# A change to a kernel

A Trainium2 kernel in raw Bass. Each change is traced through the code before it is run; then its result is given, and at the end why.

## The kernel

This version passes the check below.

~~~python
from contextlib import ExitStack
import numpy as np
import concourse.bass as bass
from concourse import mybir
F32 = mybir.dt.float32
F32R = mybir.dt.float32r
I16 = mybir.dt.int16
I32 = mybir.dt.int32
ALU = mybir.AluOpType
ACT = mybir.ActivationFunctionType
P = 128
BATCH = 512
D = 128
TABLES = 26
SLOTS = TABLES + 1
SLOT_PITCH = 32
HID1, HID2 = 512, 256
TILES = BATCH // P
EARLY, LATE = 8, 4
RESIDENT = EARLY + LATE
GATHERED = TABLES - RESIDENT
COLUMNS = LATE + GATHERED
FIRST_SLOT = 1 + EARLY
FIRST_GROUPS = [(0, 4), (4, 4), (8, 4), (12, 4), (16, 2)]
LATER_GROUPS = [(4, 4), (8, 4), (12, 3), (15, 2), (17, 1)]
NG = 5
T_BANKS = 3
PAIRS = [(r, r + 1) for r in range(0, RESIDENT, 2)]
EARLY_PAIRS = EARLY // 2
RAW_PAIRS = 3
SPLIT_PAIRS = 2
MASKS = 6
AHEAD = 3
QUADS = 4
MATMULS = P // QUADS
HALF = (SLOTS - 1) // 2
ROW_PITCH = 40
K_ROWS = 9
K_PAIRS = K_ROWS * HALF
K_TILES = SLOTS // K_ROWS
EARLY_GROUPS = [[0], [1], [2, 3], []]
SPREAD = 6
MASKS_AHEAD = 3
WARM_UP, WARM_KEEP = 2, 4
KNOWN_ON_DVE = 6
B1, B2, W3, ROW_ID = 0, HID1 // P, HID1 // P + HID2 // P, HID1 // P + 2 * (HID2 // P)
W1D, W1P, W2, W_END = 0, 2 * HID1, (2 + K_TILES) * HID1, (2 + K_TILES) * HID1 + (HID1 // P) * HID2
def build(nc, dense_t, ids, spread_ids, other_ids, early, late, gathered, weights, columns, out):
    n_rows = [a.shape[1] // (2 * D) for a in early for _ in range(2)] + [t.shape[0] // P for t in late]
    assert all(n_rows[a] == n_rows[b] for a, b in PAIRS)
    kinds = sorted(set(n_rows))
    row_id = {n: ROW_ID + sum(kinds[:i]) for i, n in enumerate(kinds)}
    most = max(n_rows)
    first_step = [sum(n_rows[a] for a, _ in PAIRS[:b]) for b in range(len(PAIRS) + 1)]
    single = n_rows[0]
    assert AHEAD <= single and 2 * MASKS > single
    def masks_to(step):
        return step + min(step, single)
    with ExitStack() as ctx:
        def sb(name, shape, dt=F32):
            return ctx.enter_context(nc.sbuf_tensor(name, shape, dt))
        def sem(name):
            return ctx.enter_context(nc.semaphore(name))
        ids_sb = sb("ids_sb", [P, ids.shape[1]], I32)
        emb = sb("emb", [P, COLUMNS + GATHERED, D])
        ident = sb("ident", [P, P])
        table = sb("table", [P, RAW_PAIRS, 2 * most * D])
        high = sb("high", [P, SPLIT_PAIRS, 2 * most * D], F32R)
        low = sb("low", [P, SPLIT_PAIRS, 2 * most * D], F32R)
        ids_h = sb("ids_h", [P, RESIDENT, BATCH], I16)
        id_rows = sb("id_rows", [SPREAD, BATCH], I16)
        id_exact = sb("id_exact", [SPREAD, BATCH], F32R)
        row_of = sb("row_of", [SPREAD, SPREAD, P], F32R)
        mask = sb("mask", [P, MASKS, 2, BATCH], F32R)
        known = sb("known", [D, 1 + RESIDENT, BATCH])
        xT = sb("xT", [D, MATMULS, QUADS, SLOT_PITCH])
        inter_s = sb("inter_s", [P, SLOTS * (ROW_PITCH + 1) + 1])
        pairs_s = sb("pairs_s", [P, K_TILES, K_PAIRS])
        pairs = sb("pairs", [P, K_TILES, P])
        w_sb = sb("w_sb", [P, W_END])
        w1_sum = sb("w1_sum", [P, HID1])
        col_sb = sb("col_sb", [P, columns.shape[1]])
        h1 = sb("h1", [P, HID1 // P, P])
        h2 = sb("h2", [P, HID2 // P, P])
        table_load = sb("table_load", [1, 2])
        y_row = sb("y_row", [1, BATCH])
        prod = ctx.enter_context(nc.psum_tensor("prod", [P, MATMULS, SLOT_PITCH], F32))
        half_bank = [prod[:, h * MATMULS // 2:(h + 1) * MATMULS // 2, :].rearrange("p j g -> p (j g)")
                     for h in range(2)]
        bank = [ctx.enter_context(nc.psum_tensor(f"bank{i}", [P, 512], F32)) for i in range(6)]
        l1_bank = [bank[0], bank[1]]
        pt_bank = [bank[2], half_bank[0], half_bank[1]]
        y_bank = bank[2]
        t_bank = [bank[3], bank[4], bank[5]]
        l2_bank = half_bank
        id_bank = l1_bank + t_bank + [y_bank]
        look_banks = [l1_bank, half_bank, l1_bank, half_bank, [t_bank[0], t_bank[2]], half_bank]
        s_ids = sem("s_ids")
        s_spread_ids = sem("s_spread_ids")
        s_other_ids = sem("s_other_ids")
        s_id_exact = sem("s_id_exact")
        s_row_of = sem("s_row_of")
        s_spread = sem("s_spread")
        s_ids_h = sem("s_ids_h")
        s_table = [sem(f"s_table{i}") for i in range(1 + len(PAIRS))]
        s_dense = sem("s_dense")
        s_w = sem("s_w")
        s_col = sem("s_col")
        s_gather_first = [sem(f"s_gather_first{g}") for g in range(NG)]
        s_gather = [[sem(f"s_gather{i}_{g}") for g in range(NG)] for i in range(2)]
        s_first = sem("s_first")
        s_zero = sem("s_zero")
        s_ident = sem("s_ident")
        s_w1sum = sem("s_w1sum")
        s_mask = sem("s_mask")
        s_used = sem("s_used")
        s_high = sem("s_high")
        s_low = sem("s_low")
        s_known = sem("s_known")
        s_ready_act = sem("s_ready_act")
        s_ready_dve = sem("s_ready_dve")
        s_tr = sem("s_tr")
        s_pack = [sem(f"s_pack{g}") for g in range(NG)]
        s_prod = sem("s_prod")
        s_blk = sem("s_blk")
        s_wrap = sem("s_wrap")
        s_pick = [sem(f"s_pick{k}") for k in range(K_TILES)]
        s_ptr = sem("s_ptr")
        s_pair = [sem(f"s_pair{k}") for k in range(K_TILES)]
        s_l1 = sem("s_l1")
        s_h1_act = sem("s_h1_act")
        s_h1_dve = sem("s_h1_dve")
        s_l2 = sem("s_l2")
        s_h2_act = sem("s_h2_act")
        s_h2_dve = sem("s_h2_dve")
        s_l3 = sem("s_l3")
        s_y = sem("s_y")
        s_out = sem("s_out")
        blocks = inter_s[:, 0:SLOTS * ROW_PITCH].rearrange("s (g f) -> s g f", f=ROW_PITCH)
        def part_of(part, slots, r):
            n = n_rows[r] * D
            return part[:, r // 2 % slots, r % 2 * n:(r % 2 + 1) * n]
        def raw(r):
            return part_of(table, RAW_PAIRS, r)
        def split(part, r):
            return part_of(part, SPLIT_PAIRS, r)
        def samples(b):
            return slice(0 if b < EARLY_PAIRS else P, BATCH)
        def looked(r):
            n = BATCH - samples(r // 2).start
            return look_banks[r // 2][r % 2][:, 0:n]
        def made(step, b):
            return mask[:, step % MASKS, :, samples(b)]
        def made_single(r, k):
            i = r * single + k
            return mask[:, i // 2 % MASKS, i % 2, :]
        def partners(k):
            first = (ROW_PITCH + 1) * K_ROWS * k + 1
            rows = inter_s[:, first:first + K_ROWS * (ROW_PITCH + 1)]
            return rows.rearrange("s (g f) -> s g f", g=K_ROWS)[:, :, 0:HALF]
        def picked(k):
            return pairs_s[:, k, :].rearrange("s (g f) -> s g f", g=K_ROWS)
        def slots(first, n):
            return xT[:, :, :, first:first + n].rearrange("d j q f -> d q j f")
        def group_bank(g):
            return t_bank[g % T_BANKS]
        def groups(t):
            return LATER_GROUPS if t else FIRST_GROUPS
        def pack(t, g):
            first, n = groups(t)[g]
            return (slots(FIRST_SLOT + first, n),
                    group_bank(g)[:, 0:n * P].rearrange("d (f q j) -> d q j f", f=n, q=QUADS))
        def pack_known(t, first, n):
            return (slots(first, n), known[:, first:first + n, t * P:(t + 1) * P].rearrange(
                "d f (q j) -> d q j f", q=QUADS))
        def pack_looked(r):
            return (slots(1 + r, 1), looked(r)[:, 0:P].rearrange("d (f q j) -> d q j f", f=1, q=QUADS))
        def keep_looked(r):
            return known[:, 1 + r, samples(r // 2)], looked(r)
        def rows(t, c):
            return emb[:, c if t % 2 == 0 else COLUMNS - LATE + c, :]
        def w1_pairs(k):
            return w_sb[0:K_PAIRS, W1P + k * HID1:W1P + (k + 1) * HID1]
        block = ctx.enter_context(nc.Block())
        @block.sync
        def _(sp):
            sp.dma_start(ids_sb[:], ids).then_inc(s_ids, 16)
            n = single * D
            for r in range(2):
                sp.dma_start(raw(r), early[0][:, r * n:(r + 1) * n]).then_inc(s_table[r], 16)
            for b in range(1, EARLY_PAIRS):
                if b == RAW_PAIRS:
                    sp.dma_start(ids_h[:, SPREAD:, :], other_ids.partition_broadcast(P)).then_inc(s_other_ids, 16)
                    sp.dma_start(known[:, 0, :], dense_t).then_inc(s_dense, 16)
                    sp.wait_ge(s_low, 2)
                sp.dma_start(table[:, b % RAW_PAIRS, 0:2 * n_rows[2 * b] * D], early[b]).then_inc(s_table[1 + b], 16)
            sp.dma_start(w_sb[:], weights).then_inc(s_w, 16)
            for r in range(EARLY, RESIDENT):
                sp.wait_ge(s_low, 2 * (r // 2 - RAW_PAIRS) + 2)
                sp.dma_start(raw(r), late[r - EARLY].rearrange("(p k) d -> p (k d)", p=P)
                             ).then_inc(s_table[1 + r // 2], 16)
            sp.wait_ge(s_y, 1 + TILES)
            sp.dma_start(out.rearrange("b o -> o b"), y_row[:]).then_inc(s_out, 16)
            sp.wait_ge(s_out, 16)
        @block.gpsimd
        def _(pool):
            nc.gpsimd.memset(ident[:], 0.0).then_inc(s_zero, 1)
            pool.wait_ge(s_zero, 1)
            nc.gpsimd.affine_select(out=ident[:], in_=ident[:], compare_op=ALU.not_equal, fill=1.0, base=0,
                                    pattern=[[-1, P]], channel_multiplier=1).then_inc(s_ident, 1)
            pool.wait_ge(s_ids, 16)
            for t in range(TILES):
                column = COLUMNS + (t - 1) * GATHERED - LATE if t else 0
                for g, (first, n) in enumerate(groups(t)):
                    if t >= 2:
                        turned = [h for h, (c, m) in enumerate(groups(t - 2)) if c < first + n]
                        pool.wait_ge(s_tr, NG * (t - 2) + turned[-1] + 1)
                    for c in range(first, first + n):
                        nc.gpsimd.indirect_dma_start(
                            out=rows(t, c), out_offset=None, in_=gathered[c],
                            in_offset=bass.IndirectOffsetOnAxis(ap=ids_sb[:, column + c:column + c + 1], axis=0),
                        ).then_inc(s_gather[t % 2][g] if t else s_gather_first[g], 16)
        @block.tensor
        def _(pe):
            def look_up_first():
                for r in range(2):
                    pe.wait_ge(s_high, r + 1)
                    for k in range(single):
                        pe.wait_ge(s_mask, r * single + k + 1)
                        nc.tensor.matmul(looked(r), split(high, r)[:, k * D:(k + 1) * D], made_single(r, k),
                                         start=(k == 0), stop=False)
                        if k == AHEAD - 1:
                            pe.wait_ge(s_low, r + 1)
                        for i in range(0 if k == AHEAD - 1 else k, k + 1) if k >= AHEAD - 1 else ():
                            nc.tensor.matmul(looked(r), split(low, r)[:, i * D:(i + 1) * D], made_single(r, i),
                                             start=False, stop=(i == single - 1)).then_inc(s_used, 1)
            def look_up(b):
                n = n_rows[2 * b]
                for k in range(n):
                    step = first_step[b] + k
                    pe.wait_ge(s_mask, masks_to(step + 1))
                    if k == 0:
                        pe.wait_ge(s_high, 2 * b + 2)
                    for r in PAIRS[b]:
                        for part in (high, low):
                            if k == 0 and part is low:
                                pe.wait_ge(s_low, r + 1)
                            mm = nc.tensor.matmul(looked(r), split(part, r)[:, k * D:(k + 1) * D],
                                                  made(step, b)[:, r % 2, :],
                                                  start=(k == 0 and part is high),
                                                  stop=(k == n - 1 and part is low))
                    mm.then_inc(s_used, 1)
            def turn(t, g):
                first, n = groups(t)[g]
                for i in range(n):
                    mm = nc.tensor.transpose(group_bank(g)[:, i * P:(i + 1) * P], rows(t, first + i), ident[:])
                mm.then_inc(s_tr, 1)
            def turn_first(g):
                if g >= T_BANKS:
                    pe.wait_ge(s_pack[g - T_BANKS], 1)
                pe.wait_ge(s_gather_first[g], 16 * FIRST_GROUPS[g][1])
                turn(0, g)
            def turn_next(p, some):
                def bank_free(g):
                    if g >= T_BANKS:
                        pe.wait_ge(s_pack[g - T_BANKS], p + 1)
                with nc.tensor.If(p == 2):
                    for g in some:
                        bank_free(g)
                        pe.wait_ge(s_gather[0][g], 16 * LATER_GROUPS[g][1])
                        turn(2, g)
                with nc.tensor.Else():
                    with nc.tensor.If(p < TILES):
                        for g in some:
                            bank_free(g)
                            pe.wait_ge(s_gather[1][g], (p + 1) * (8 * LATER_GROUPS[g][1]))
                            turn(1, g)
            def layer1(n, weights, x, last):
                return nc.tensor.matmul(l1_bank[n // 2][:, (n % 2) * P:(n % 2 + 1) * P],
                                        weights[:, n * P:(n + 1) * P], x,
                                        start=(weights is w1_sum and n % 2 == 0), stop=last,
                                        skip_group_check=True)
            def dense_part(samples):
                for n in range(HID1 // P):
                    layer1(n, w1_sum, known[:, 0, samples], False)
            def keep_busy(n):
                for _ in range(n):
                    nc.tensor.matmul(half_bank[1][:, 0:P], ident[:], ident[:], start=True, stop=True)
            pe.wait_ge(s_ident, 1)
            keep_busy(WARM_UP)
            pe.wait_ge(s_row_of, 1)
            pe.wait_ge(s_id_exact, 1)
            for r in range(SPREAD):
                nc.tensor.matmul(id_bank[r][:], row_of[:, r, :], id_exact[:], start=True, stop=True
                                 ).then_inc(s_spread, 1)
            keep_busy(WARM_KEEP)
            look_up_first()
            pe.wait_ge(s_ids_h, SPREAD)
            for b in range(EARLY_PAIRS):
                if b >= 2:
                    pe.wait_ge(s_known, 2 * b - 2)
                if b >= 1:
                    look_up(b)
                for g in EARLY_GROUPS[b]:
                    turn_first(g)
            pe.wait_ge(s_known, 6)
            pe.wait_ge(s_w1sum, 1)
            dense_part(slice(0, P))
            turn_first(NG - 1)
            with nc.tensor.Fori(1, TILES + 1) as p:
                pe.wait_ge(s_ready_act, p)
                pe.wait_ge(s_ready_dve, p)
                for i in range(MATMULS):
                    for q in range(QUADS):
                        x = xT[:, i, q, 0:SLOTS]
                        mm = nc.tensor.matmul(prod[SLOT_PITCH * q:SLOT_PITCH * q + SLOTS, i, 0:SLOTS], x, x,
                                              start=True, stop=True)
                mm.then_inc(s_prod, 1)
                turn_next(p, (0, 1))
                for k in range(K_TILES):
                    pe.wait_ge(s_pick[k], p)
                    if k == 0:
                        pe.wait_ge(s_y, p)
                    nc.tensor.transpose(pt_bank[k][0:K_PAIRS, 0:P], pairs_s[:, k, :],
                                        ident[:]).then_inc(s_ptr, 1)
                pe.wait_ge(s_pair[0], p)
                for n in range(HID1 // P):
                    layer1(n, w1_pairs(0), pairs[0:K_PAIRS, 0, :], False)
                for n in range(HID1 // P):
                    for k in range(1, K_TILES):
                        if n == 0:
                            pe.wait_ge(s_pair[k], p)
                        mm = layer1(n, w1_pairs(k), pairs[0:K_PAIRS, k, :], k == K_TILES - 1)
                    if n % 2:
                        mm.then_inc(s_l1, 1)
                turn_next(p, (2, 3))
                for half in range(2):
                    pe.wait_ge((s_h1_act, s_h1_dve)[half], p)
                    for m in range(HID2 // P):
                        for c in (2 * half, 2 * half + 1):
                            first = W2 + c * HID2 + m * P
                            mm = nc.tensor.matmul(l2_bank[m][:, 0:P], w_sb[:, first:first + P], h1[:, c, :],
                                                  start=(c == 0), stop=(c == HID1 // P - 1))
                        if half == 1:
                            mm.then_inc(s_l2, 1)
                with nc.tensor.If(p < TILES):
                    dense_part(bass.ds((p % TILES) * P, P))
                turn_next(p, (4,))
                with nc.tensor.If(p == 1):
                    pe.wait_ge(s_pack[2], 2)
                    pe.wait_ge(s_pack[3], 2)
                    pe.wait_ge(s_h2_act, 1)
                    pe.wait_ge(s_h2_dve, 1)
                    for b in range(EARLY_PAIRS, len(PAIRS)):
                        look_up(b)
                    pe.wait_ge(s_known, 8)
                for m in range(HID2 // P):
                    pe.wait_ge((s_h2_act, s_h2_dve)[m], p)
                    mm = nc.tensor.matmul(y_bank[0:1, 0:P], col_sb[:, W3 + m:W3 + m + 1],
                                          h2[:, m, :], start=(m == 0), stop=(m == HID2 // P - 1))
                mm.then_inc(s_l3, 1)
        @block.vector
        def _(dve):
            def pack_group(t, g):
                dve.wait_ge(s_tr, t * NG + g + 1)
                nc.vector.tensor_copy(*pack(t, g)).then_inc(s_ready_dve if g == 4 and t != 1 else s_pack[g], 1)
            def mask_first(r, k):
                i = r * single + k
                if i >= 2 * MASKS:
                    dve.wait_ge(s_used, i - 2 * MASKS + 1)
                row = row_id[single] + k
                nc.vector.tensor_scalar(made_single(r, k), ids_h[:, r, :], col_sb[:, row:row + 1], None,
                                        ALU.is_equal).then_inc(s_mask, 1)
            def make_mask(b, k):
                step = first_step[b] + k
                if step >= MASKS:
                    dve.wait_ge(s_used, masks_to(step - MASKS + 1))
                row = row_id[n_rows[2 * b]] + k
                nc.vector.tensor_scalar(made(step, b), ids_h[:, 2 * b:2 * b + 2, samples(b)],
                                        col_sb[:, row:row + 1], None, ALU.is_equal).then_inc(s_mask, 1)
            def lower_part(r):
                b = r // 2
                if b >= SPLIT_PAIRS:
                    dve.wait_ge(s_used, masks_to(first_step[b - SPLIT_PAIRS + 1]))
                dve.wait_ge(s_high, r + 1)
                nc.vector.tensor_tensor(split(low, r), raw(r), split(high, r).bitcast(F32),
                                        ALU.subtract).then_inc(s_low, 1)
            def take_and_keep_last(b):
                dve.wait_ge(s_used, masks_to(first_step[b + 1]))
                nc.vector.tensor_copy(*pack_looked(2 * b))
                kept = nc.vector.tensor_copy(*keep_looked(2 * b))
                if b >= EARLY_PAIRS:
                    kept.then_inc(s_ready_dve, 1)
            nc.vector.memset(table_load[:], 0.0).then_inc(s_first, 1)
            dve.wait_ge(s_ident, 1)
            nc.vector.tensor_copy(row_of[:], ident[0:SPREAD, 0:SPREAD].unsqueeze(2).to_broadcast([SPREAD, SPREAD, P])
                                  ).then_inc(s_row_of, 1)
            dve.wait_ge(s_spread_ids, 16)
            nc.vector.tensor_copy(id_exact[:], id_rows[:]).then_inc(s_id_exact, 1)
            dve.wait_ge(s_col, 16)
            for r in range(2):
                dve.wait_ge(s_ids_h, r + 1)
                for k in range(single):
                    mask_first(r, k)
                    if k == AHEAD - 1:
                        lower_part(r)
            for b in range(1, EARLY_PAIRS):
                if 2 * b < SPREAD:
                    dve.wait_ge(s_ids_h, 2 * b + 2)
                else:
                    dve.wait_ge(s_other_ids, 16)
                    dve.wait_ge(s_w, 16)
                    nc.vector.tensor_tensor(w1_sum[:], w_sb[:, W1D:W1D + HID1], w_sb[:, W1D + HID1:W1D + 2 * HID1],
                                            ALU.add).then_inc(s_w1sum, 1)
                for k in range(n_rows[2 * b]):
                    make_mask(b, k)
                    if k in (0, 1):
                        lower_part(2 * b + k)
            late_masks = [(b, k) for b in range(EARLY_PAIRS, len(PAIRS)) for k in range(n_rows[2 * b])]
            lower_part(EARLY)
            lower_part(EARLY + 1)
            for b, k in late_masks[:MASKS_AHEAD]:
                make_mask(b, k)
            take_and_keep_last(EARLY_PAIRS - 1)
            pack_group(0, 4)
            for t in range(TILES):
                more = t + 1 < TILES
                dve.wait_ge(s_prod, t + 1)
                if t >= 1:
                    dve.wait_ge(s_pick[1], t)
                for rows in (slice(0, K_ROWS), slice(K_ROWS, SLOTS)):
                    nc.vector.transpose(blocks[:, rows, 0:MATMULS],
                                        prod[:, :, rows].rearrange("p j g -> p g j")).then_inc(s_blk, 1)
                dve.wait_ge(s_blk, 2 * t + 2)
                nc.vector.tensor_copy(blocks[:, SLOTS - HALF:SLOTS, SLOTS:SLOTS + HALF],
                                      blocks[:, SLOTS - HALF:SLOTS, 0:HALF]).then_inc(s_wrap, 1)
                dve.wait_ge(s_wrap, t + 1)
                nc.vector.tensor_copy(picked(2), partners(2)).then_inc(s_pick[2], 1)
                if more:
                    pack_group(t + 1, 0)
                dve.wait_ge(s_ptr, t * K_TILES + 3)
                nc.vector.tensor_copy(pairs[0:K_PAIRS, 2, :], pt_bank[2][0:K_PAIRS, 0:P]).then_inc(s_pair[2], 1)
                if t == 0:
                    lower_part(EARLY + 2)
                elif more:
                    nc.vector.tensor_copy(*pack_known(t + 1, 0, KNOWN_ON_DVE))
                dve.wait_ge(s_l1, t * 2 + 2)
                for n in (2, 3):
                    h = nc.vector.tensor_scalar(h1[:, n, :], l1_bank[1][:, (n - 2) * P:(n - 1) * P],
                                                col_sb[:, B1 + n:B1 + n + 1], 0.0, ALU.add, ALU.max)
                h.then_inc(s_h1_dve, 1)
                if more:
                    pack_group(t + 1, 2)
                dve.wait_ge(s_l2, t * 2 + 2)
                nc.vector.tensor_scalar(h2[:, 1, :], l2_bank[1][:, 0:P], col_sb[:, B2 + 1:B2 + 2], 0.0,
                                        ALU.add, ALU.max).then_inc(s_h2_dve, 1)
                if more:
                    pack_group(t + 1, 4)
                if t == 0:
                    for i, (b, k) in enumerate(late_masks[MASKS_AHEAD:]):
                        make_mask(b, k)
                        if i == 2:
                            lower_part(EARLY + 3)
                    take_and_keep_last(len(PAIRS) - 1)
        @block.scalar
        def _(act):
            def pack_group(t, g):
                act.wait_ge(s_tr, t * NG + g + 1)
                nc.scalar.copy(*pack(t, g)).then_inc(s_ready_act if g == 3 and t >= 2 else s_pack[g], 1)
            def keep(b):
                act.wait_ge(s_used, masks_to(first_step[b + 1]))
                for r in PAIRS[b]:
                    nc.scalar.copy(*keep_looked(r)).then_inc(s_known, 1)
            def take_and_keep_last(b):
                act.wait_ge(s_used, masks_to(first_step[b + 1]))
                nc.scalar.copy(*pack_looked(2 * b + 1))
                nc.scalar.copy(*keep_looked(2 * b + 1)).then_inc(s_ready_act, 1)
            def upper_parts(b):
                if b >= SPLIT_PAIRS:
                    act.wait_ge(s_used, masks_to(first_step[b - SPLIT_PAIRS + 1]))
                for r in PAIRS[b]:
                    if b == 0:
                        act.wait_ge(s_table[r], 16)
                    else:
                        act.wait_ge(s_table[1 + b], 16 if b < EARLY_PAIRS else 32)
                    nc.scalar.copy(split(high, r), raw(r)).then_inc(s_high, 1)
            def spread_row(r):
                act.wait_ge(s_spread, r + 1)
                nc.scalar.copy(ids_h[:, r, :], id_bank[r][:]).then_inc(s_ids_h, 1)
            act.dma_start(col_sb[:], columns).then_inc(s_col, 16)
            act.dma_start(id_rows[:], spread_ids).then_inc(s_spread_ids, 16)
            act.wait_ge(s_first, 1)
            nc.scalar.activation(table_load[0:1, 1:2], table_load[0:1, 0:1], ACT.Relu).then_inc(s_y, 1)
            act.wait_ge(s_col, 16)
            for r in range(2):
                spread_row(r)
            upper_parts(0)
            for r in range(2, SPREAD):
                spread_row(r)
            upper_parts(1)
            keep(0)
            upper_parts(2)
            pack_group(0, 0)
            keep(1)
            upper_parts(3)
            pack_group(0, 1)
            keep(2)
            upper_parts(4)
            pack_group(0, 2)
            pack_group(0, 3)
            act.wait_ge(s_dense, 16)
            act.wait_ge(s_known, 6)
            nc.scalar.copy(*pack_known(0, 0, 1 + EARLY - 2))
            take_and_keep_last(EARLY_PAIRS - 1)
            upper_parts(5)
            for t in range(TILES):
                more = t + 1 < TILES
                for k in (0, 1):
                    if k == 0:
                        act.wait_ge(s_blk, 2 * t + 1)
                    else:
                        act.wait_ge(s_wrap, t + 1)
                    nc.scalar.copy(picked(k), partners(k)).then_inc(s_pick[k], 1)
                for k in (0, 1):
                    act.wait_ge(s_ptr, t * K_TILES + k + 1)
                    nc.scalar.copy(pairs[0:K_PAIRS, k, :], pt_bank[k][0:K_PAIRS, 0:P]).then_inc(s_pair[k], 1)
                if more:
                    pack_group(t + 1, 1)
                if t == 0:
                    act.wait_ge(s_ready_dve, 1)
                    nc.scalar.copy(*pack_known(1, 0, EARLY - 2))
                elif more:
                    nc.scalar.copy(*pack_known(t + 1, KNOWN_ON_DVE, 1 + RESIDENT - KNOWN_ON_DVE))
                act.wait_ge(s_l1, t * 2 + 1)
                for n in (0, 1):
                    h = nc.scalar.activation(h1[:, n, :], l1_bank[0][:, n * P:(n + 1) * P], ACT.Relu,
                                             bias=col_sb[:, B1 + n:B1 + n + 1])
                h.then_inc(s_h1_act, 1)
                if more:
                    pack_group(t + 1, 3)
                act.wait_ge(s_l2, t * 2 + 1)
                nc.scalar.activation(h2[:, 0, :], l2_bank[0][:, 0:P], ACT.Relu,
                                     bias=col_sb[:, B2:B2 + 1]).then_inc(s_h2_act, 1)
                if t == 0:
                    nc.scalar.copy(*pack_known(1, EARLY - 2, 3))
                    keep(EARLY_PAIRS)
                    act.wait_ge(s_known, 8)
                    nc.scalar.copy(*pack_known(1, 1 + EARLY, LATE - 2))
                    take_and_keep_last(len(PAIRS) - 1)
                act.wait_ge(s_l3, t + 1)
                nc.scalar.copy(y_row[0:1, t * P:(t + 1) * P], y_bank[0:1, 0:P]).then_inc(s_y, 1)
def kernel(**inputs):
    import concourse.bacc as bacc
    from concourse.bass_utils import run_bass_kernel_spmd
    tables = [np.asarray(inputs[f"tbl_{f}"]) for f in range(TABLES)]
    by_size = sorted(range(TABLES), key=lambda f: tables[f].shape[0])
    small = by_size[:RESIDENT]
    large = sorted(by_size[RESIDENT:])
    feature = [0] + [f + 1 for f in small + large]
    def padded(a, rows):
        return np.pad(a, ((0, rows - a.shape[0]), (0, 0)))
    per_part = {f: -(-tables[f].shape[0] // P) for f in small}
    resident = {f: padded(tables[f], P * per_part[f]) for f in small}
    row_of = {}
    for a in range(SLOTS):
        for b in range(a + 1, SLOTS):
            row_of[a, b] = D + len(row_of)
    order = []
    for g in range(SLOTS):
        for k in range(1, HALF + 1):
            a, b = feature[g], feature[(g + k) % SLOTS]
            order.append(row_of[min(a, b), max(a, b)])
    w1 = np.asarray(inputs["W_top1"])
    w2 = np.asarray(inputs["W_top2"])
    pair_rows = w1[order].reshape(K_TILES, K_PAIRS, HID1)
    ids = np.asarray(inputs["ids"])
    per_tile = ids.reshape(TILES, P, TABLES)
    columns = [np.asarray(inputs[name]).reshape(-1, P).T for name in ("b_top1", "b_top2", "W_top3")]
    row_id = [np.arange(P * n, dtype=np.float32).reshape(P, n) for n in sorted(set(per_part.values()))]
    arrays = {
        "dense_t": np.asarray(inputs["r_dense_features"]).T,
        "ids": np.concatenate([per_tile[0][:, small[EARLY:] + large]] + [per_tile[t][:, large] for t in range(1, TILES)],
                              axis=1),
        "spread_ids": ids[:, small[:SPREAD]].T.astype(np.int16),
        "other_ids": ids[:, small[SPREAD:]].T.astype(np.int16),
        **{f"early{b}": np.concatenate([resident[f].reshape(P, -1) for f in small[2 * b:2 * b + 2]], axis=1)
           for b in range(EARLY_PAIRS)},
        **{f"late{i}": resident[f] for i, f in enumerate(small[EARLY:])},
        **{f"tbl_{f}": tables[f] for f in large},
        "weights": np.concatenate([w1[:D], w1[w1.shape[0] - D:]] + [padded(k, P) for k in pair_rows]
                                  + list(w2.reshape(-1, P, HID2)), axis=1),
        "columns": np.concatenate(columns + row_id, axis=1),
    }
    nc = bacc.Bacc("TRN2", target_bir_lowering=False, num_devices=1)
    sent, aps = {}, {}
    for name, a in arrays.items():
        a = np.ascontiguousarray(a)
        sent[f"in_{name}"] = a
        aps[name] = nc.dram_tensor(f"in_{name}", a.shape, mybir.dt.from_np(a.dtype), kind="ExternalInput").ap()
    out = nc.dram_tensor("out_y", (BATCH, 1), F32, kind="ExternalOutput").ap()
    late = [aps[f"late{i}"] for i in range(LATE)]
    build(nc, aps["dense_t"], aps["ids"], aps["spread_ids"], aps["other_ids"],
          [aps[f"early{b}"] for b in range(EARLY_PAIRS)], late, late + [aps[f"tbl_{f}"] for f in large],
          aps["weights"], aps["columns"], out)
    r = run_bass_kernel_spmd(nc, [sent], core_ids=[0])
    return r.results[0]["out_y"]
~~~

## The check

Each version is built for the chip and then run in the instruction-level simulator with its race detector on. The run must end, and the outputs must be finite and agree with the reference within bounds. A version can fail by a data race, a semaphore race, a deadlock, NaN or inf, wrong values, a read of memory that it has not written, or a refusal by the build. The simulator fills memory that was never written with NaN and refuses most reads of bytes that still belong to an earlier tile.

## Change 1, to the kernel above

~~~diff
--- before.py
+++ after.py
@@ -30,7 +30,9 @@
 RAW_PAIRS = 3
 SPLIT_PAIRS = 2
 MASKS = 6
-AHEAD = 3
+PIECE = 4
+AHEAD = (2, 3)
+MASKS_ON_ACT = 2
 QUADS = 4
 MATMULS = P // QUADS
 HALF = (SLOTS - 1) // 2
@@ -53,9 +55,13 @@
     most = max(n_rows)
     first_step = [sum(n_rows[a] for a, _ in PAIRS[:b]) for b in range(len(PAIRS) + 1)]
     single = n_rows[0]
-    assert AHEAD <= single and 2 * MASKS > single
-    def masks_to(step):
+    pieces = single // PIECE
+    assert single == pieces * PIECE and 2 * MASKS > single
+    def used_to(step):
         return step + min(step, single)
+    def made_on_dve(b, k):
+        early = min(b, EARLY_PAIRS) - 1
+        return used_to(first_step[b]) + k + 1 - MASKS_ON_ACT * (early + (b < EARLY_PAIRS))
     with ExitStack() as ctx:
         def sb(name, shape, dt=F32):
             return ctx.enter_context(nc.sbuf_tensor(name, shape, dt))
@@ -72,6 +78,7 @@
         id_exact = sb("id_exact", [SPREAD, BATCH], F32R)
         row_of = sb("row_of", [SPREAD, SPREAD, P], F32R)
         mask = sb("mask", [P, MASKS, 2, BATCH], F32R)
+        apart = sb("apart", [P, 2, BATCH], I16)
         known = sb("known", [D, 1 + RESIDENT, BATCH])
         xT = sb("xT", [D, MATMULS, QUADS, SLOT_PITCH])
         inter_s = sb("inter_s", [P, SLOTS * (ROW_PITCH + 1) + 1])
@@ -113,7 +120,11 @@
         s_ident = sem("s_ident")
         s_w1sum = sem("s_w1sum")
         s_mask = sem("s_mask")
+        s_apart = sem("s_apart")
+        s_mask_act = sem("s_mask_act")
         s_used = sem("s_used")
+        s_high_piece = sem("s_high_piece")
+        s_low_piece = sem("s_low_piece")
         s_high = sem("s_high")
         s_low = sem("s_low")
         s_known = sem("s_known")
@@ -144,6 +155,8 @@
             return part_of(table, RAW_PAIRS, r)
         def split(part, r):
             return part_of(part, SPLIT_PAIRS, r)
+        def piece(table_part, i):
+            return table_part[:, i * PIECE * D:(i + 1) * PIECE * D]
         def samples(b):
             return slice(0 if b < EARLY_PAIRS else P, BATCH)
         def looked(r):
@@ -186,17 +199,19 @@
         def _(sp):
             sp.dma_start(ids_sb[:], ids).then_inc(s_ids, 16)
             n = single * D
-            for r in range(2):
-                sp.dma_start(raw(r), early[0][:, r * n:(r + 1) * n]).then_inc(s_table[r], 16)
+            for i in range(pieces):
+                sp.dma_start(piece(raw(0), i), piece(early[0], i)).then_inc(s_table[0], 16)
+            sp.dma_start(raw(1), early[0][:, n:2 * n]).then_inc(s_table[1], 16)
             for b in range(1, EARLY_PAIRS):
                 if b == RAW_PAIRS:
                     sp.dma_start(ids_h[:, SPREAD:, :], other_ids.partition_broadcast(P)).then_inc(s_other_ids, 16)
                     sp.dma_start(known[:, 0, :], dense_t).then_inc(s_dense, 16)
-                    sp.wait_ge(s_low, 2)
+                    sp.wait_ge(s_low_piece, pieces)
+                    sp.wait_ge(s_low, 1)
                 sp.dma_start(table[:, b % RAW_PAIRS, 0:2 * n_rows[2 * b] * D], early[b]).then_inc(s_table[1 + b], 16)
             sp.dma_start(w_sb[:], weights).then_inc(s_w, 16)
             for r in range(EARLY, RESIDENT):
-                sp.wait_ge(s_low, 2 * (r // 2 - RAW_PAIRS) + 2)
+                sp.wait_ge(s_low, 2 * (r // 2 - RAW_PAIRS) + 1)
                 sp.dma_start(raw(r), late[r - EARLY].rearrange("(p k) d -> p (k d)", p=P)
                              ).then_inc(s_table[1 + r // 2], 16)
             sp.wait_ge(s_y, 1 + TILES)
@@ -222,29 +237,48 @@
                         ).then_inc(s_gather[t % 2][g] if t else s_gather_first[g], 16)
         @block.tensor
         def _(pe):
-            def look_up_first():
-                for r in range(2):
-                    pe.wait_ge(s_high, r + 1)
-                    for k in range(single):
-                        pe.wait_ge(s_mask, r * single + k + 1)
-                        nc.tensor.matmul(looked(r), split(high, r)[:, k * D:(k + 1) * D], made_single(r, k),
-                                         start=(k == 0), stop=False)
-                        if k == AHEAD - 1:
-                            pe.wait_ge(s_low, r + 1)
-                        for i in range(0 if k == AHEAD - 1 else k, k + 1) if k >= AHEAD - 1 else ():
-                            nc.tensor.matmul(looked(r), split(low, r)[:, i * D:(i + 1) * D], made_single(r, i),
-                                             start=False, stop=(i == single - 1)).then_inc(s_used, 1)
+            def upper(r, k):
+                pe.wait_ge(s_mask, r * single + k + 1)
+                nc.tensor.matmul(looked(r), split(high, r)[:, k * D:(k + 1) * D], made_single(r, k),
+                                 start=(k == 0), stop=False)
+            def lower(r, k):
+                nc.tensor.matmul(looked(r), split(low, r)[:, k * D:(k + 1) * D], made_single(r, k),
+                                 start=False, stop=(k == single - 1)).then_inc(s_used, 1)
+            def look_up_piece(i):
+                rows = range(i * PIECE, (i + 1) * PIECE)
+                pe.wait_ge(s_high_piece, i + 1)
+                for k in rows[:AHEAD[0]]:
+                    upper(0, k)
+                pe.wait_ge(s_low_piece, i + 1)
+                for k in rows[:AHEAD[0]]:
+                    lower(0, k)
+                for k in rows[AHEAD[0]:]:
+                    upper(0, k)
+                    lower(0, k)
+            def look_up_second():
+                pe.wait_ge(s_high, 1)
+                for k in range(AHEAD[1]):
+                    upper(1, k)
+                pe.wait_ge(s_low, 1)
+                for k in range(AHEAD[1]):
+                    lower(1, k)
+                for k in range(AHEAD[1], single):
+                    upper(1, k)
+                    lower(1, k)
             def look_up(b):
                 n = n_rows[2 * b]
                 for k in range(n):
                     step = first_step[b] + k
-                    pe.wait_ge(s_mask, masks_to(step + 1))
+                    if b < EARLY_PAIRS and k < MASKS_ON_ACT:
+                        pe.wait_ge(s_mask_act, MASKS_ON_ACT * (b - 1) + k + 1)
+                    else:
+                        pe.wait_ge(s_mask, made_on_dve(b, k))
                     if k == 0:
-                        pe.wait_ge(s_high, 2 * b + 2)
+                        pe.wait_ge(s_high, 2 * b + 1)
                     for r in PAIRS[b]:
                         for part in (high, low):
                             if k == 0 and part is low:
-                                pe.wait_ge(s_low, r + 1)
+                                pe.wait_ge(s_low, r)
                             mm = nc.tensor.matmul(looked(r), split(part, r)[:, k * D:(k + 1) * D],
                                                   made(step, b)[:, r % 2, :],
                                                   start=(k == 0 and part is high),
@@ -294,7 +328,9 @@
                 nc.tensor.matmul(id_bank[r][:], row_of[:, r, :], id_exact[:], start=True, stop=True
                                  ).then_inc(s_spread, 1)
             keep_busy(WARM_KEEP)
-            look_up_first()
+            for i in range(pieces):
+                look_up_piece(i)
+            look_up_second()
             pe.wait_ge(s_ids_h, SPREAD)
             for b in range(EARLY_PAIRS):
                 if b >= 2:
@@ -374,19 +410,23 @@
             def make_mask(b, k):
                 step = first_step[b] + k
                 if step >= MASKS:
-                    dve.wait_ge(s_used, masks_to(step - MASKS + 1))
+                    dve.wait_ge(s_used, used_to(step - MASKS + 1))
                 row = row_id[n_rows[2 * b]] + k
                 nc.vector.tensor_scalar(made(step, b), ids_h[:, 2 * b:2 * b + 2, samples(b)],
                                         col_sb[:, row:row + 1], None, ALU.is_equal).then_inc(s_mask, 1)
             def lower_part(r):
                 b = r // 2
                 if b >= SPLIT_PAIRS:
-                    dve.wait_ge(s_used, masks_to(first_step[b - SPLIT_PAIRS + 1]))
-                dve.wait_ge(s_high, r + 1)
+                    dve.wait_ge(s_used, used_to(first_step[b - SPLIT_PAIRS + 1]))
+                dve.wait_ge(s_high, r)
                 nc.vector.tensor_tensor(split(low, r), raw(r), split(high, r).bitcast(F32),
                                         ALU.subtract).then_inc(s_low, 1)
+            def lower_piece(i):
+                dve.wait_ge(s_high_piece, i + 1)
+                nc.vector.tensor_tensor(piece(split(low, 0), i), piece(raw(0), i), piece(split(high, 0), i).bitcast(F32),
+                                        ALU.subtract).then_inc(s_low_piece, 1)
             def take_and_keep_last(b):
-                dve.wait_ge(s_used, masks_to(first_step[b + 1]))
+                dve.wait_ge(s_used, used_to(first_step[b + 1]))
                 nc.vector.tensor_copy(*pack_looked(2 * b))
                 kept = nc.vector.tensor_copy(*keep_looked(2 * b))
                 if b >= EARLY_PAIRS:
@@ -398,12 +438,16 @@
             dve.wait_ge(s_spread_ids, 16)
             nc.vector.tensor_copy(id_exact[:], id_rows[:]).then_inc(s_id_exact, 1)
             dve.wait_ge(s_col, 16)
-            for r in range(2):
-                dve.wait_ge(s_ids_h, r + 1)
-                for k in range(single):
-                    mask_first(r, k)
-                    if k == AHEAD - 1:
-                        lower_part(r)
+            dve.wait_ge(s_ids_h, 1)
+            for k in range(single):
+                mask_first(0, k)
+                if k % PIECE == AHEAD[0] - 1:
+                    lower_piece(k // PIECE)
+            dve.wait_ge(s_ids_h, 2)
+            for k in range(single):
+                mask_first(1, k)
+                if k == AHEAD[1] - 1:
+                    lower_part(1)
             for b in range(1, EARLY_PAIRS):
                 if 2 * b < SPREAD:
                     dve.wait_ge(s_ids_h, 2 * b + 2)
@@ -412,17 +456,19 @@
                     dve.wait_ge(s_w, 16)
                     nc.vector.tensor_tensor(w1_sum[:], w_sb[:, W1D:W1D + HID1], w_sb[:, W1D + HID1:W1D + 2 * HID1],
                                             ALU.add).then_inc(s_w1sum, 1)
-                for k in range(n_rows[2 * b]):
+                for r in PAIRS[b]:
+                    lower_part(r)
+                    make_mask(b, MASKS_ON_ACT + r % 2)
+                for k in range(MASKS_ON_ACT + 2, n_rows[2 * b]):
                     make_mask(b, k)
-                    if k in (0, 1):
-                        lower_part(2 * b + k)
             late_masks = [(b, k) for b in range(EARLY_PAIRS, len(PAIRS)) for k in range(n_rows[2 * b])]
             lower_part(EARLY)
             lower_part(EARLY + 1)
+            take_and_keep_last(EARLY_PAIRS - 1)
+            pack_group(0, 4)
             for b, k in late_masks[:MASKS_AHEAD]:
                 make_mask(b, k)
-            take_and_keep_last(EARLY_PAIRS - 1)
-            pack_group(0, 4)
+            lower_part(EARLY + 2)
             for t in range(TILES):
                 more = t + 1 < TILES
                 dve.wait_ge(s_prod, t + 1)
@@ -441,7 +487,7 @@
                 dve.wait_ge(s_ptr, t * K_TILES + 3)
                 nc.vector.tensor_copy(pairs[0:K_PAIRS, 2, :], pt_bank[2][0:K_PAIRS, 0:P]).then_inc(s_pair[2], 1)
                 if t == 0:
-                    lower_part(EARLY + 2)
+                    lower_part(EARLY + 3)
                 elif more:
                     nc.vector.tensor_copy(*pack_known(t + 1, 0, KNOWN_ON_DVE))
                 dve.wait_ge(s_l1, t * 2 + 2)
@@ -457,10 +503,8 @@
                 if more:
                     pack_group(t + 1, 4)
                 if t == 0:
-                    for i, (b, k) in enumerate(late_masks[MASKS_AHEAD:]):
+                    for b, k in late_masks[MASKS_AHEAD:]:
                         make_mask(b, k)
-                        if i == 2:
-                            lower_part(EARLY + 3)
                     take_and_keep_last(len(PAIRS) - 1)
         @block.scalar
         def _(act):
@@ -468,22 +512,38 @@
                 act.wait_ge(s_tr, t * NG + g + 1)
                 nc.scalar.copy(*pack(t, g)).then_inc(s_ready_act if g == 3 and t >= 2 else s_pack[g], 1)
             def keep(b):
-                act.wait_ge(s_used, masks_to(first_step[b + 1]))
+                act.wait_ge(s_used, used_to(first_step[b + 1]))
                 for r in PAIRS[b]:
                     nc.scalar.copy(*keep_looked(r)).then_inc(s_known, 1)
             def take_and_keep_last(b):
-                act.wait_ge(s_used, masks_to(first_step[b + 1]))
+                act.wait_ge(s_used, used_to(first_step[b + 1]))
                 nc.scalar.copy(*pack_looked(2 * b + 1))
                 nc.scalar.copy(*keep_looked(2 * b + 1)).then_inc(s_ready_act, 1)
             def upper_parts(b):
                 if b >= SPLIT_PAIRS:
-                    act.wait_ge(s_used, masks_to(first_step[b - SPLIT_PAIRS + 1]))
+                    act.wait_ge(s_used, used_to(first_step[b - SPLIT_PAIRS + 1]))
+                act.wait_ge(s_table[1 + b], 16 if b < EARLY_PAIRS else 32)
                 for r in PAIRS[b]:
-                    if b == 0:
-                        act.wait_ge(s_table[r], 16)
-                    else:
-                        act.wait_ge(s_table[1 + b], 16 if b < EARLY_PAIRS else 32)
                     nc.scalar.copy(split(high, r), raw(r)).then_inc(s_high, 1)
+            def upper_parts_first():
+                for i in range(pieces):
+                    act.wait_ge(s_table[0], 16 * (i + 1))
+                    nc.scalar.copy(piece(split(high, 0), i), piece(raw(0), i)).then_inc(s_high_piece, 1)
+                act.wait_ge(s_table[1], 16)
+                nc.scalar.copy(split(high, 1), raw(1)).then_inc(s_high, 1)
+            def make_masks(b):
+                for k in range(MASKS_ON_ACT):
+                    step = first_step[b] + k
+                    made_here = MASKS_ON_ACT * (b - 1) + k
+                    act.wait_ge(s_used, used_to(step - MASKS + 1))
+                    if made_here:
+                        act.wait_ge(s_mask_act, made_here)
+                    row = row_id[n_rows[2 * b]] + k
+                    nc.scalar.activation(apart[:], ids_h[:, 2 * b:2 * b + 2, :], ACT.Abs,
+                                         bias=col_sb[:, row:row + 1], scale=-1.0).then_inc(s_apart, 1)
+                    act.wait_ge(s_apart, made_here + 1)
+                    nc.scalar.activation(made(step, b), apart[:], ACT.Relu, bias=1.0, scale=-1.0
+                                         ).then_inc(s_mask_act, 1)
             def spread_row(r):
                 act.wait_ge(s_spread, r + 1)
                 nc.scalar.copy(ids_h[:, r, :], id_bank[r][:]).then_inc(s_ids_h, 1)
@@ -494,16 +554,20 @@
             act.wait_ge(s_col, 16)
             for r in range(2):
                 spread_row(r)
-            upper_parts(0)
+            upper_parts_first()
             for r in range(2, SPREAD):
                 spread_row(r)
             upper_parts(1)
+            make_masks(1)
             keep(0)
             upper_parts(2)
             pack_group(0, 0)
+            make_masks(2)
             keep(1)
             upper_parts(3)
             pack_group(0, 1)
+            act.wait_ge(s_other_ids, 16)
+            make_masks(3)
             keep(2)
             upper_parts(4)
             pack_group(0, 2)
~~~

### Trace

1. The diff, in order.
- Constants: `AHEAD` becomes `(2, 3)`; `PIECE = 4` and `MASKS_ON_ACT = 2` are new.
- `masks_to` is renamed `used_to`; `made_on_dve` and `pieces` are new.
- Buffer `apart`: [P, 2, 512] int16, 2 KiB per partition.
- Semaphores `s_apart`, `s_mask_act`, `s_high_piece`, `s_low_piece`.
- SP: table 0 arrives as `pieces` DMAs, all on `s_table[0]`; the `s_low` thresholds drop by one, because table 0 now counts on the piece semaphores.
- PE: `look_up_piece`, `look_up_second`, and new mask waits in `look_up`.
- DVE: `lower_piece`, reordered masks, `lower_part(EARLY + 2)` and `lower_part(EARLY + 3)` moved earlier.
- ACT: `upper_parts_first`, and `make_masks` through `apart`.

2. Size of `single`. `n_rows` comes from the inputs and is not printed. The asserts require a multiple of 4 below 12, so it is 4 or 8. With 4, `pieces` would be 1 and the piece machinery would do nothing; the change only makes sense with 8, giving `pieces = 2`. The numbers below use 8.

3. Table 0 loads. SP runs `sp.dma_start(piece(raw(0), i), piece(early[0], i)).then_inc(s_table[0], 16)` for i = 0 and 1, with no wait between. Both are in flight, and the final value is 32. ACT runs `act.wait_ge(s_table[0], 16 * (i + 1))`, then copies `piece(raw(0), i)`. At i = 0 the wait is for 16. Can that 16 be reached without all of piece 0? The Trainium skill, on why a DMA increments its semaphore by 16, says that each SDMA engine posts its own +1, that engines finish independently, and that with two DMAs in flight on one semaphore a wait for the first multiple can pass before the first DMA has fully landed. Ten increments of piece 0 with six of piece 1 make 16. Being on one SP queue does not help, as the same page says that completion is not FIFO per issuing engine. No other ACT wait stands between: before it come `s_col`, `s_first` and `s_spread`, none tied to this load. The wait can be met by different increments, and the copy of `raw(0)` piece 0 is then unordered with part of its DMA. The wait for 32 at i = 1 is sound.

4. Do the other shared DMA semaphores have the same shape? Late tables put two DMAs on `s_table[1 + r // 2]`, but ACT waits for the full 32. `s_gather_first[g]` is waited on at `16 * FIRST_GROUPS[g][1]`, the whole group. Old table 0 and table 1 used separate semaphores with 16 each. Only the new wait asks for a partial sum.

5. `s_low` after renumbering. SP's reload for b = 3 overwrites slot 0: `s_low_piece >= 2` and `s_low >= 1` cover tables 0 and 1. For r = 8 the threshold is 2*(4-3)+1 = 3, tables 1 to 3; for r = 10 it is 5, tables 1 to 5. `lower_part(r)` waits `s_high >= r`, and ACT's increments for tables 1..r make r. These agree.

6. `made_on_dve`. DVE posts 16 masks for pair 0, then n-2 per early pair. For b = 1, k = 2: 16 + 3 - 2 = 17, the next mask. For b = 2, k = 2: 16 + n1 + 3 - 4 = n1 + 15, one beyond 16 + n1 - 2. For b = 4, k = 0 the subtraction is 6, three pairs of two. DVE makes k = 2 and 3 through `MASKS_ON_ACT + r % 2`, then 4 on, so the order is kept.

7. Mask slots. `make_masks(1)` at step 8 writes slot 2, last used by singles 4 and 5; `used_to(3)` is 6, which covers them. PE increments `s_used` in ascending k because `lower` runs ascending within each piece.

8. `make_masks(1)` reads `ids_h[:, 2:4, :]`. The writers are ACT's own `spread_row(2)` and `spread_row(3)`, incrementing `s_ids_h` to 4. Is the read ordered? ACT waits `s_used >= 6`, but PE's first six lower matmuls depend only on table 0's masks, which need `s_ids_h >= 1`. No `s_ids_h` wait precedes the activation. Two copies of `upper_parts(1)` stand between. The Trainium skill reports a ScalarE accumulator output read stale by the next op and says that same-engine read-after-write is treated as needing a semaphore; at this distance overlap is unlikely in time, yet nothing formally orders it. This is a second, weaker suspicion. For b = 2, `s_used` of at least 16 + n1 - 5 implies PE passed `s_ids_h >= 6` once n1 exceeds 5, and b = 3 reads rows guarded by `s_other_ids`.

9. `apart` itself. The Relu waits `s_apart >= made_here + 1`; the next Abs waits `s_mask_act >= made_here` before overwriting. Both hazards close. The values: |row - id| in int16, then max(0, 1 - d), which is 1 only for d = 0. Ids are small integers, so the result equals `is_equal`.

10. Deadlock. DVE makes masks 0 and 1, then `lower_piece(0)` needs `s_high_piece` 1 from ACT, which needs only the DMA. PE does uppers 0 and 1, waits for the piece, then lowers. `mask_first(1, 4)` is index 12 and waits `s_used >= 1`, already reached. ACT's `make_masks(2)` needs part of `look_up(1)`, whose inputs come earlier; `make_masks(3)` needs part of `look_up(2)`, which needs `s_known >= 2` from `keep(0)`, issued before. PE's `look_up(3)` needs `s_known >= 4` from `keep(1)`, also before. No cycle is found.

11. Moved `lower_part(EARLY + 2)`. It needs `s_high >= 10`, from `upper_parts(5)`, which ACT runs before its tile loop; both wait only on `used_to(first_step[4])`, the end of the early lookups. Then `lower_part(EARLY + 3)` needs 11, the same source. This place holds.

12. Weighing. Steps 5 to 7 and 9 to 11 close. Step 8 leaves an unordered same-engine read. Step 3 is met earlier in the program and is structural: the first wait for 16 on `s_table[0]` can be filled by increments of two DMAs in flight. The expected first report is a semaphore race there, with the data race of the same copy or of step 8 as the alternative.

Verdict before the run: it fails with a semaphore race (chance of passing: 8 in 100).

### Result

The version failed with a semaphore race.

~~~text
SemaphoreRace: Activation (I-1139) waits for semaphore $107 s_table0 >= 16, which can be met by SP (I-53) (incremented it to 16) and also by SP (I-54) (incremented it to 32): on hardware the wait may pass after either.
~~~

## Trying a fix

Step 3 found it: Activation I-1139 waits for $107 s_table0 >= 16, while SP I-53 and I-54, the two piece loads, both feed that count. Each piece needs its own semaphore. Step 8's unordered read of ids_h before make_masks(1) is closed too, by waiting for s_ids_h >= 4.

~~~diff
--- before.py
+++ after.py
@@ -111,4 +111,5 @@
         s_ids_h = sem("s_ids_h")
         s_table = [sem(f"s_table{i}") for i in range(1 + len(PAIRS))]
+        s_table_piece = [sem(f"s_table_piece{i}") for i in range(pieces)]
         s_dense = sem("s_dense")
         s_w = sem("s_w")
@@ -201,5 +202,5 @@
             n = single * D
             for i in range(pieces):
-                sp.dma_start(piece(raw(0), i), piece(early[0], i)).then_inc(s_table[0], 16)
+                sp.dma_start(piece(raw(0), i), piece(early[0], i)).then_inc(s_table_piece[i], 16)
             sp.dma_start(raw(1), early[0][:, n:2 * n]).then_inc(s_table[1], 16)
             for b in range(1, EARLY_PAIRS):
@@ -528,5 +529,5 @@
             def upper_parts_first():
                 for i in range(pieces):
-                    act.wait_ge(s_table[0], 16 * (i + 1))
+                    act.wait_ge(s_table_piece[i], 16)
                     nc.scalar.copy(piece(split(high, 0), i), piece(raw(0), i)).then_inc(s_high_piece, 1)
                 act.wait_ge(s_table[1], 16)
@@ -559,4 +560,5 @@
                 spread_row(r)
             upper_parts(1)
+            act.wait_ge(s_ids_h, 4)
             make_masks(1)
             keep(0)
~~~

Each piece wait now has exactly one DMA that can satisfy it, and both loads stay in flight together. The four spread copies that `s_ids_h` counts precede the new wait on ACT, so it cannot deadlock, and rows 2 and 3 are complete before `Abs` reads them. Two semaphores are added, about 74 in all. The remaining risk is a fault that the first report hid, in the mask counts or in the ScalarE masks' values; the recount finds none. Chance of passing: 85 in 100.

The patched version passed the check.

The run confirms that the patched version passes, though it was not run on a chip. The piece semaphores cure the reported fault, and both loads stay in flight together. `s_table[0]` is left allocated and unused. "The four spread copies that `s_ids_h` counts" is wrong: it counts six, `SPREAD`, and the wait needs four. No run tested that wait alone, so its need is not proven.

## Why change 1 failed

The rule comes from the message, and the Trainium skill's DMA page gives the hardware reason: a wait must not be meetable by a different in-flight DMA than the one it stands for. Before the change, `s_table[0]` and `s_table[1]` each counted one DMA of 16, so neither wait could borrow an increment. On a chip the copy could read stale bytes: that page records stale partitions in one trn2 test program with a shared semaphore.

The trace in hindsight. The forecast was right. Step 3 decided it, with the right pair and wait.

Step 4, "Only the new wait asks for a partial sum", is false: at p = 1 `s_gather[1][g]` is awaited at 16 per column, and t = 3 later doubles it; `s_tr` orders the two rounds.

Step 8, "Two copies of `upper_parts(1)` stand between", undercounts: `spread_row(4)` and `spread_row(5)` make four. Its claim that the first six lower matmuls "depend only on table 0's masks" is also false: they wait for `s_high_piece` and `s_low_piece` too, but neither of these needs `spread_row(2)` or `spread_row(3)`, so the doubt stands.

Step 10, "which needs only the DMA", is false: ACT runs `spread_row(0)` and `spread_row(1)` first, and these wait for PE's `s_spread`; the matmuls that post it come before `look_up_piece`, so there is still no cycle.

Step 11, "both wait only on `used_to(first_step[4])`", is false: `upper_parts(5)` also waits for 32 on `s_table[6]`.

Step 2 inferred `single` = 8; two increments, to 16 and 32, confirm two pieces. The results leave step 8's doubt open, since the patched version adds its wait together with the piece semaphores.

To carry over. When one load is split into several DMAs, check each wait for less than the total: if the pieces share a semaphore and are in flight together, a partial count does not say which piece has landed.
